# A change to a kernel

A Trainium2 kernel in raw Bass. Each change is traced through the code before it is run; then its result is given, and at the end why.

## The inputs

From the reference program:

~~~python
kernel_name = 'mk_xattn_ffn_d1_seqx_r4_625a29'
~~~

The reference program's inputs, by name, type and shape:

~~~text
x: float32 [4, 1024, 256]
ctx_1024: float32 [4, 154, 256]
L0_xattn_Wq: float32 [256, 256]
L0_xattn_Wk: float32 [256, 256]
L0_xattn_Wv: float32 [256, 256]
L0_xattn_Wp: float32 [256, 256]
L0_xattn_bp: float32 [256]
L0_xattn_ln_g: float32 [16]
L0_xattn_ln_b: float32 [16]
L0_ffn_W_r: float32 [256, 256]
L0_ffn_W_k: float32 [256, 256]
L0_ffn_W_v: float32 [256, 256]
L0_ffn_mu_r: float32 [256]
L0_ffn_mu_k: float32 [256]
~~~

## The kernel

This version passes the check below. Parts that the changes do not touch are left out, as marked.

~~~python
from contextlib import ExitStack
import numpy as np
import concourse.bass as bass
from concourse import mybir
ALU = mybir.AluOpType
ACT = mybir.ActivationFunctionType
F32 = mybir.dt.float32
F32R = mybir.dt.float32r
I32 = mybir.dt.int32
AX_X = mybir.AxisListType.X
P = 128
B, N, C = 4, 1024, 256
M, H, D = 154, 16, 16
SCALE = 8.0 / D
EPS = 1e-5
T = 512
BLOCKS = B * N // T
J = T // P
KC = C // P
G = H // 2
GROUPS = H // 4
M0, M1 = P, M - P
SLOT = 32
KPAD = M + 6
ROW_HI, ROW_HI2, ROW_LO, ROW_ONE, ROW_MAX, ROWS = 0, 32, 64, 96, 98, 102
WQ, WK, WV, WP, FR, FK, FV = range(7)
NW = 7
AUX_MU_R, AUX_MU_K, AUX_G, AUX_B, AUX_BP, AUX_ID = 0, 2, 4, 20, 36, 36 + C
AUX = AUX_ID + P
def wait(eng, sem, value):
    if isinstance(value, int) and value <= 0:
        return
    eng.wait_ge(sem, value)
class Steps:
    def __init__(self, eng, sem, before):
        self.eng, self.sem, self.before, self.n = eng, sem, before, 0
    def then(self, ins):
        self.n += 1
        ins.then_inc(self.sem, 1)
        self.eng.wait_ge(self.sem, self.before + self.n)
def xattn_ffn(nc, x, context, weights, aux, out):
    x_rows = x.rearrange("(t j p) c -> t p j c", j=J, p=P)
    out_rows = out.rearrange("(t j p) c -> t p j c", j=J, p=P)
    with ExitStack() as stack:
        def sb(name, shape, dt=F32):
            return stack.enter_context(nc.sbuf_tensor(name, shape, dt))
        def ps(name, shape):
            return stack.enter_context(nc.psum_tensor(name, shape, F32))
        def sem(name):
            return stack.enter_context(nc.semaphore(name))
# ... lines 51 to 72 left out
        x_in = sb("x_in", [P, 2, J, C])
# ... lines 74 to 92 left out
        on = sb("on", [P, J, C])
# ... lines 94 to 104 left out
        ps_w = ps("ps_w", [P, 2, T])
        def sems(text):
            return [sem(name) for name in text.split()]
        aux_in, wq_in, wkv_in, w_rest_in, cx_in, x_landed, zeroed, centred, w_steps = sems(
            "aux_in wq_in wkv_in w_rest_in cx_in x_landed zeroed centred w_steps")
        kp_ready, kf_copied, v_copied, k0_steps, pk_steps, k_products, k_scaled, k_steps, ks_ready = sems(
            "kp_ready kf_copied v_copied k0_steps pk_steps k_products k_scaled k_steps ks_ready")
        kt_ready, kt_copied, keys_odd = sems("kt_ready kt_copied keys_odd")
        mv1_ready, rs1_ready, xn1_ready, x1t_ready, x1t_copied = sems("mv1_ready rs1_ready xn1_ready x1t_ready x1t_copied")
        q_ready, q_squared, q_steps, qn_ready = sems("q_ready q_squared q_steps qn_ready")
# ... lines 115 to 123 left out
        ln1_steps, ln2_steps, p1_steps, p2_steps, xk_begun, xr_begun, xk_ready, xr_ready = sems(
            "ln1_steps ln2_steps p1_steps p2_steps xk_begun xr_begun xk_ready xr_ready")
        k2_ready, relu_ready, kact_ready = sems("k2_ready relu_ready kact_ready")
        r_ready, tanh_ready, gate_ready, kv2_ready, gated, out_ready, stored, last_ready, last_stored = sems(
            "r_ready tanh_ready gate_ready kv2_ready gated out_ready stored last_ready last_stored")
        ZEROED = 14
        Q_STEPS = 12
        KP_STEPS = 3
        QH, KH = J * H, 2 * H
        UNITS = 2 * J
        EXPS = 5 * GROUPS
        block = stack.enter_context(nc.Block())
        def rounds(eng, one_round):
            one_round(0, 0, 0, False, True)
            with eng.Fori(0, (BLOCKS - 2) // 2) as i:
                one_round(2 * i + 1, i + 1, 1, True, True)
                one_round(2 * i + 2, i + 1, 0, True, True)
            one_round(BLOCKS - 1, B, 1, True, False)
        @block.sync
        def _(sp):
            def load_x(t, par):
                sp.dma_start(x_in[:, par], x_rows[t]).then_inc(x_landed, 16)
            def load_context(b):
                if not (isinstance(b, int) and b == 0):
                    wait(sp, kp_ready, 2 * b)
                sp.dma_start(cx[:, :, 0:M], context[b]).then_inc(cx_in, 16)
            def copy_keys(b):
                wait(sp, o_ready, GROUPS * 2 * b)
                sp.dma_start(kb[0:ROWS, 1].bitcast(F32), kb[0:ROWS, 0].bitcast(F32)).then_inc(keys_odd, 16)
                sp.dma_start(kr[0:ROWS, 1].bitcast(F32), kr[0:ROWS, 0].bitcast(F32)).then_inc(keys_odd, 16)
                sp.dma_start(vm[:, 1], vm[:, 0]).then_inc(keys_odd, 16)
# ... lines 155 to 163 left out
            def place_maxima(t, par, gr):
                wait(sp, ct_copied, GROUPS * t + gr + 1)
                for g in range(2):
                    sp.dma_start(xq[ROW_MAX:ROWS, par, 2 * gr + g, :].bitcast(F32),
                                 ct[4 * g:4 * g + 4, :]).then_inc(max_placed[g], 16)
            def one_round(t, b, par, finish, prepare):
                if prepare:
                    load_x(t + 1, 1 - par)
                    if par == 1:
                        load_context(b)
                if par == 0:
                    copy_keys(b)
                place_maxima(t, par, 1)
                place_maxima(t, par, 2)
                if prepare:
                    stack_queries(t + 1, 1 - par)
                place_maxima(t, par, 3)
                if prepare:
                    place_maxima(t + 1, 1 - par, 0)
            load_x(0, 0)
            sp.dma_start(aux_sb[:, :], aux).then_inc(aux_in, 16)
            sp.wait_ge(zeroed, 1)
            load_context(0)
            stack_queries(0, 0)
# ... lines 188 to 195 left out
        def _(pe):
            reader = [[], []]
            def free(hf):
                for sem_, count in reader[hf]:
                    wait(pe, sem_, count)
            def transpose_tiles(src, hf, done):
                for j in range(J):
                    last = pe.transpose(ps_w[:, hf, P * j:P * j + P], src[:, j, P * hf:P * hf + P], ident)
                last.then_inc(done, 1)
# ... lines 205 to 218 left out
            def x1_transposed(t):
                pe.wait_ge(xn1_ready, t + 1)
                for hf in range(2):
                    free(hf)
                    transpose_tiles(xn, hf, x1t_ready)
                    reader[hf] = [(x1t_copied, 2 * t + hf + 1)]
            def queries(t, hf):
                pe.wait_ge(x1t_copied, 2 * (t + 1))
                free(hf)
                project_rows(x1t, WQ, hf, q_ready)
                reader[hf] = [(q_squared, 2 * t + hf + 1)]
            def q_transposed(t):
                for hf in range(2):
                    free(hf)
                    pe.wait_ge(qn_ready, 2 * (t + 1))
                    transpose_tiles(qn, hf, qt_ready)
                    reader[hf] = [(ql_ready, 2 * t + hf + 1)]
            def keys(b):
                pe.wait_ge(cx_in, 16 * (b + 1))
                for ch in range(2):
                    free(ch)
                    for kc in range(KC):
                        last = pe.matmul(ps_w[:, ch, :], cx[:, kc, P * ch:P * ch + P],
                                         w[:, kc, WK:WV + 1, :].rearrange("p a b -> p (a b)"),
                                         start=(kc == 0), stop=(kc == KC - 1))
                    last.then_inc(kp_ready, 1)
                    reader[ch] = [(v_copied, b + 1)]
# ... lines 246 to 278 left out
            def maxima_transposed(m):
                pe.wait_ge(cs_ready, m + 1)
                for j in range(J):
                    last = pe.transpose(ps_b[0:8, 0, P * j:P * j + P], cs[:, j].rearrange("p g q -> p (g q)"), ident)
                last.then_inc(ct_ready, 1)
# ... lines 284 to 298 left out
            def weigh_values(t, par, gr):
                pe.wait_ge(e_ready, EXPS * t + 5 * gr + 5)
                wait(pe, on_ready, GROUPS * t + gr)
                pe.matmul(ps_o[:, :], vr[:, par, gr, :], e[:, (5 * gr + 4) % 10, :], start=True, stop=False,
                          skip_group_check=True)
                for k in range(4):
                    last = pe.matmul(ps_o[SLOT * k:SLOT * k + SLOT, :], vm[:, par, 4 * gr + k, :],
                                     e[:, (5 * gr + k) % 10, :], start=False, stop=True,
                                     skip_group_check=True)
                last.then_inc(o_ready, 1)
            def values_transposed(t, gr):
                pe.wait_ge(o_copied, GROUPS * t + gr + 1)
                for j in range(J):
                    last = pe.transpose(ps_o[:, P * j:P * j + P], osb[:, P * j:P * j + P], ident)
                last.then_inc(on_t_ready, 1)
            def o_transposed(t):
                pe.wait_ge(on_ready, GROUPS * (t + 1))
                for hf in range(2):
                    pe.wait_ge(gated, 2 * t + hf + 1)
                    transpose_tiles(on, hf, ot_ready)
                    reader[hf] = [(ot_split, 2 * t + hf + 1)]
            def out_projection(t, hf):
                free(hf)
                pe.wait_ge(ot_split, 2 * (t + 1))
                project_parts(ot, qh, wp_high, wp_low, hf, y_ready)
                reader[hf] = [(x2_ready, 2 * t + hf + 1)]
            def x2_transposed(t):
                for hf in range(2):
                    free(hf)
                    pe.wait_ge(xn2_ready, t + 1)
                    transpose_tiles(xn, hf, x2t_ready)
                    reader[hf] = [(x2t_copied, 2 * t + hf + 1)]
            def ffn_keys(t, hf):
                free(hf)
                pe.wait_ge(xk_ready, 2 * (t + 1))
                for kc in range(KC):
                    last = pe.matmul(ps_w[:, hf, :], w[:, kc, FK, P * hf:P * hf + P], xk[:, kc, :],
                                     start=(kc == 0), stop=(kc == KC - 1))
                last.then_inc(k2_ready, 1)
                reader[hf] = [(relu_ready, 2 * t + hf + 1)]
            def ffn_gate(t, hf):
                free(hf)
                pe.wait_ge(xr_ready, 2 * (t + 1))
                project_rows(xr, FR, hf, r_ready)
                reader[hf] = [(tanh_ready, 2 * t + hf + 1)]
            def ffn_values(t, hf):
                free(hf)
                pe.wait_ge(kact_ready, 2 * (t + 1))
                project_rows(xd, FV, hf, kv2_ready)
                reader[hf] = [(gated, 2 * t + hf + 3)]
            def one_round(t, b, par, finish, prepare):
                score_units(t, b, par, 1, 0, 1)
                if finish:
                    o_transposed(t - 1)
                attend(t, par, 0, 3)
                score_units(t, b, par, 1, 2, 3)
                attend(t, par, 4, 4)
                score_units(t, b, par, 1, 4, 5)
                if prepare and par == 1:
                    keys(b)
                elif finish:
                    out_projection(t - 1, 0)
                weigh_values(t, par, 0)
                score_units(t, b, par, 1, 6, 7)
                if prepare and par == 1:
                    out_projection(t - 1, 0)
                if finish:
                    out_projection(t - 1, 1)
                maxima_transposed(GROUPS * t + 1)
                if prepare:
                    x1_transposed(t + 1)
                values_transposed(t, 0)
                score_units(t, b, par, 2, 0, 1)
                if prepare:
                    queries(t + 1, 0)
                attend(t, par, 5, 7)
                if prepare:
                    queries(t + 1, 1)
                score_units(t, b, par, 2, 2, 3)
                attend(t, par, 8, 9)
                score_units(t, b, par, 2, 4, 7)
                weigh_values(t, par, 1)
                maxima_transposed(GROUPS * t + 2)
                if finish:
                    x2_transposed(t - 1)
                values_transposed(t, 1)
                score_units(t, b, par, 3, 0, 1)
                if prepare:
                    q_transposed(t + 1)
                attend(t, par, 10, 13)
                if finish:
                    ffn_keys(t - 1, 0)
                score_units(t, b, par, 3, 2, 3)
                if finish:
                    ffn_keys(t - 1, 1)
                score_units(t, b, par, 3, 4, 5)
                attend(t, par, 14, 14)
                score_units(t, b, par, 3, 6, 7)
                weigh_values(t, par, 2)
                maxima_transposed(GROUPS * t + 3)
                if prepare and par == 1:
                    keys_transposed(b, 0, 3)
                elif finish:
                    ffn_gate(t - 1, 0)
                values_transposed(t, 2)
                if prepare and par == 1:
                    keys_transposed(b, 4, 5)
                    ffn_gate(t - 1, 0)
                if finish:
                    ffn_gate(t - 1, 1)
                if prepare:
                    score_units(t + 1, b, 1 - par, 0, 0, 1)
                attend(t, par, 15, 18)
                if prepare:
                    score_units(t + 1, b, 1 - par, 0, 2, 3)
                attend(t, par, 19, 19)
                if prepare:
                    score_units(t + 1, b, 1 - par, 0, 4, 5)
                if finish:
                    ffn_values(t - 1, 0)
                if prepare:
                    score_units(t + 1, b, 1 - par, 0, 6, 7)
                weigh_values(t, par, 3)
                if prepare:
                    maxima_transposed(GROUPS * (t + 1))
                values_transposed(t, 3)
                if finish:
                    ffn_values(t - 1, 1)
            pe.wait_ge(aux_in, 16)
            x1_transposed(0)
            pe.wait_ge(centred, 1)
            keys(0)
            pe.wait_ge(centred, 2)
            for hf in range(2):
                queries(0, hf)
# ... lines 434 to 437 left out
            pe.wait_ge(wp_split, 1)
            rounds(pe, one_round)
            last = BLOCKS - 1
            o_transposed(last)
            for hf in range(2):
                free(hf)
                out_projection(last, hf)
# ... lines 445 to 452 left out
        def _(act):
# ... lines 454 to 459 left out
            def norm1(t, par):
                normalize_rows(0, t, x_in[:, par], rs1_ready, xn1_ready)
            def norm2(t):
                normalize_rows(1, t, x2, rs2_ready, xn2_ready)
            def x1_copy(t):
                for hf in range(2):
                    act.wait_ge(x1t_ready, 2 * t + hf + 1)
                    nc.scalar.activation(x1t[:, hf, :], ps_w[:, hf, :], ACT.Copy).then_inc(x1t_copied, 1)
            def q_copy(t, hf):
                act.wait_ge(q_ready, 2 * t + hf + 1)
                nc.scalar.activation(qn[:, 2 * hf:2 * hf + 2, :].rearrange("p j c -> p (j c)"),
                                     ps_w[:, hf, :], ACT.Copy)
                nc.scalar.activation(ql[:, hf, :], ps_w[:, hf, :], ACT.Square).then_inc(q_squared, 1)
            def q_high(t):
                for hf in range(2):
                    act.wait_ge(qt_ready, 2 * t + hf + 1)
                    nc.scalar.activation(qh[:, hf, :], ps_w[:, hf, :],
                                         ACT.Copy).then_inc(qh_ready, 1)
# ... lines 478 to 503 left out
            def maxima_copy(m):
                for placed in max_placed:
                    wait(act, placed, 16 * m)
                act.wait_ge(ct_ready, m + 1)
                nc.scalar.activation(ct[:, :], ps_b[0:8, 0, :], ACT.Copy).then_inc(ct_copied, 1)
            def exponentials(t, first, last):
                for n in range(first, last + 1):
                    if n % 5 == 0:
                        wait(act, o_ready, GROUPS * t + n // 5 - 1)
                    act.wait_ge(a_ready, EXPS * t + n + 1)
                    nc.scalar.activation(e[:, n % 10, :], ps_a[:, n % 3, :], ACT.Exp).then_inc(e_ready, 1)
            def o_copy(t, gr):
                act.wait_ge(o_ready, GROUPS * t + gr + 1)
                nc.scalar.activation(osb[:, :], ps_o[:, :], ACT.Copy).then_inc(o_copied, 1)
            def on_copy(t):
                for hf in range(2):
                    act.wait_ge(ot_ready, 2 * t + hf + 1)
                    nc.scalar.activation(ot[:, hf, :], ps_w[:, hf, :], ACT.Copy).then_inc(ot_copied, 1)
# ... lines 522 to 528 left out
            def scale_before(t, par, mixed, begun):
                first = KC if mixed is xr else 0
                act.wait_ge(x2t_copied, 2 * (t + 1))
                for hf in range(2):
                    nc.scalar.activation(mixed[:, hf, :], x2t[:, par, hf, 0:T], ACT.Copy,
                                         scale=rest[:, first + hf:first + hf + 1]).then_inc(begun, 1)
            def ffn_relu(t):
                for hf in range(2):
                    act.wait_ge(k2_ready, 2 * t + hf + 1)
                    nc.scalar.activation(xd[:, hf, :], ps_w[:, hf, :], ACT.Relu).then_inc(relu_ready, 1)
            def ffn_square(t):
                for hf in range(2):
                    act.wait_ge(relu_ready, 2 * t + hf + 1)
                    nc.scalar.activation(xd[:, hf, :], xd[:, hf, :], ACT.Square).then_inc(kact_ready, 1)
            def ffn_tanh(t, hf):
                if hf == 0:
                    wait(act, stored, 16 * (t + 1))
                act.wait_ge(r_ready, 2 * t + hf + 1)
                nc.scalar.activation(rt[:, 2 * hf:2 * hf + 2, :].rearrange("p j c -> p (j c)"),
                                     ps_w[:, hf, :], ACT.Tanh, scale=0.5).then_inc(tanh_ready, 1)
            def ffn_gate(t):
                act.wait_ge(tanh_ready, 2 * (t + 1))
                gate = rt[:, :, :].rearrange("p j c -> p (j c)")
                nc.scalar.activation(gate, gate, ACT.Copy, scale=0.5, bias=0.5).then_inc(gate_ready, 1)
            def one_round(t, b, par, finish, prepare):
                if finish:
                    on_copy(t - 1)
                exponentials(t, 0, 4)
                if prepare and par == 1:
                    keys_copy(b)
                if prepare:
                    norm1(t + 1, 1 - par)
                o_copy(t, 0)
                maxima_copy(GROUPS * t + 1)
                if prepare:
                    x1_copy(t + 1)
                if prepare:
                    q_copy(t + 1, 0)
                exponentials(t, 5, 7)
                if prepare:
                    q_copy(t + 1, 1)
                exponentials(t, 8, 9)
                if finish:
                    norm2(t - 1)
                o_copy(t, 1)
                maxima_copy(GROUPS * t + 2)
                if finish:
                    x2_copy(t - 1, 1 - par)
                    scale_before(t - 1, 1 - par, xk, xk_begun)
                if prepare:
                    q_high(t + 1)
                exponentials(t, 10, 12)
                if finish:
                    scale_before(t - 1, 1 - par, xr, xr_begun)
                exponentials(t, 13, 13)
                if finish:
                    ffn_relu(t - 1)
                exponentials(t, 14, 14)
                if finish:
                    ffn_square(t - 1)
                o_copy(t, 2)
                maxima_copy(GROUPS * t + 3)
                if prepare and par == 1:
                    keys_stacked(b, 0, 5)
                if finish:
                    for hf in range(2):
                        ffn_tanh(t - 1, hf)
                exponentials(t, 15, 17)
                exponentials(t, 18, 19)
                if finish:
                    ffn_gate(t - 1)
                o_copy(t, 3)
                if prepare:
                    maxima_copy(GROUPS * (t + 1))
            act.dma_start(w[:, :, WK:WV + 1, :], weights[:, :, WK:WV + 1, :]).then_inc(wkv_in, 16)
            act.dma_start(w[:, :, WQ, :], weights[:, :, WQ, :]).then_inc(wq_in, 16)
            act.dma_start(w[:, :, WV + 1:NW, :], weights[:, :, WV + 1:NW, :]).then_inc(w_rest_in, 16)
            norm1(0, 0)
            x1_copy(0)
# ... lines 608 to 610 left out
            q_high(0)
            act.wait_ge(w_rest_in, 16)
            nc.scalar.activation(wp_high[:, :, :], w[:, :, WP, :], ACT.Copy).then_inc(w_high, 1)
            keys_stacked(0, 0, 5)
            maxima_copy(0)
            rounds(act, one_round)
            last = BLOCKS - 1
            on_copy(last)
# ... lines 619 to 628 left out
        def _(dve):
            K_STEPS = 2
# ... lines 631 to 634 left out
            def guess(steps, heads_):
                v, h, y, squares = (qst[:, s, heads_] for s in (0, 1, 2, 4))
                steps.then(dve.tensor_scalar(v, squares, 1.0 / D, EPS, ALU.mult, ALU.add))
                dve.tensor_scalar(h, v, -0.5, None, ALU.mult)
                steps.then(dve.tensor_scalar(y.bitcast(I32), v.bitcast(I32), -0.5, float(0x5F3759DF),
                                             ALU.mult, ALU.add))
            def newton(steps, heads_, times):
                h, y, a = (qst[:, s, heads_] for s in (1, 2, 3))
                for _ in range(times):
                    steps.then(dve.tensor_tensor(a, y, y, ALU.mult))
                    steps.then(dve.tensor_tensor(a, a, h, ALU.mult))
                    steps.then(dve.scalar_tensor_tensor(y, a, 1.5, y, ALU.add, ALU.mult))
# ... lines 647 to 652 left out
                for j in range(J):
                    last = dve.bn_aggr(mv[:, which, j, :], st[:, which, j, :])
                last.then_inc(done, 1)
            def norm1_statistics(t, par):
                dve.wait_ge(x_landed, 16 * (t + 1))
                row_statistics(0, t, x_in[:, par], mv1_ready)
            def norm2_statistics(t):
                dve.wait_ge(x2_ready, 2 * (t + 1))
                row_statistics(1, t, x2, mv2_ready)
            def square_sums_q(t, hf):
                dve.wait_ge(q_squared, 2 * t + hf + 1)
                return dve.tensor_reduce(qst[:, 4, 2 * H * hf:2 * H * hf + 2 * H], heads(ql[:, hf, :]), AX_X, ALU.add)
            def square_sums_k(b):
                dve.wait_ge(kf_copied, b + 1)
                return dve.tensor_reduce(qst[:, 4, QH:QH + KH], kt[:, :, :].rearrange("p a (h d) -> p (a h) d", d=D),
                                         AX_X, ALU.add)
            def queries(t):
                for hf in range(2):
                    half = heads(qn[:, 2 * hf:2 * hf + 2, :].rearrange("p j c -> p (j c)"))
                    dve.tensor_tensor(half, half, spread(qst[:, 2, 2 * H * hf:2 * H * hf + 2 * H], 2 * H),
                                      ALU.mult).then_inc(qn_ready, 1)
            def q_low(t):
                for hf in range(2):
                    dve.wait_ge(qh_ready, 2 * t + hf + 1)
                    dve.tensor_tensor(ql[:, hf, :].bitcast(F32R), ps_w[:, hf, :], qh[:, hf, :].bitcast(F32),
                                      ALU.subtract).then_inc(ql_ready, 1)
            def place_values(b):
                wait(dve, o_ready, GROUPS * (2 * b - 1))
                wait(dve, keys_odd, 64 * b)
                dve.wait_ge(kf_copied, b + 1)
                dve.tensor_copy(vm[:, 0, :, 0:D], heads(ps_w[:, 0, C:2 * C]))
                for k in range(4):
                    last = dve.tensor_copy(
                        vr[SLOT * k:SLOT * k + M1, 0, :, SLOT * k:SLOT * k + D],
                        ps_w[0:M1, 1, C:2 * C].rearrange("p (a k d) -> p a k d", k=4, d=D)[:, :, k, :])
                last.then_inc(v_copied, 1)
# ... lines 689 to 710 left out
            def maxima(m, first, last):
                for u in range(first, last + 1):
                    dve.wait_ge(b_ready, UNITS * m + u + 1)
                    dve.tensor_reduce(nmax[:, u // 2, 2 * (u % 2):2 * (u % 2) + 2],
                                      ps_b[:, u % 2, 0:2 * M].rearrange("p (a m) -> p a m", a=2),
                                      AX_X, ALU.max, negate=True).then_inc(b_read, 1)
            def split_maxima(m):
                dve.wait_ge(b_read, UNITS * (m + 1))
                by_head = nmax[:, :, :].rearrange("p j q -> p (j q)")
                high, low = (cs[:, :, :, :].rearrange("p j g (a s) -> p (j g a) s", s=2)[:, :, s] for s in range(2))
                dve.tensor_copy(high.bitcast(F32R), by_head).then_inc(c_steps, 1)
                dve.wait_ge(c_steps, m + 1)
                dve.tensor_tensor(low.bitcast(F32R), by_head, high, ALU.subtract).then_inc(cs_ready, 1)
            def divide(t, gr):
                dve.wait_ge(on_t_ready, GROUPS * t + gr + 1)
                by_slot = ps_o[:, :].rearrange("p (j k d) -> p j k d", k=4, d=SLOT)
                dve.reciprocal(rl[:, :, :], by_slot[:, :, :, D]).then_inc(o_steps, 1)
                dve.wait_ge(o_steps, GROUPS * t + gr + 1)
                dve.tensor_tensor(on[:, :, 4 * D * gr:4 * D * gr + 4 * D].rearrange("p j (k d) -> p j k d", d=D),
                                  by_slot[:, :, :, 0:D], rl[:, :, :].unsqueeze(3).broadcast_to([P, J, 4, D]),
                                  ALU.mult).then_inc(on_ready, 1)
# ... lines 732 to 736 left out
            def residual(t, par, hf):
                if hf == 0:
                    dve.wait_ge(out_ready, 2 * t + 1)
                dve.wait_ge(y_ready, 2 * t + hf + 1)
                dve.tensor_tensor(x2[:, 2 * hf:2 * hf + 2, :].rearrange("p j c -> p (j c)"), ps_w[:, hf, :],
                                  xb[:, par, 2 * hf:2 * hf + 2, :].rearrange("p j c -> p (j c)"),
                                  ALU.add).then_inc(x2_ready, 1)
            def mix(t, par, mixed, begun, done, mu):
                for hf in range(2):
                    dve.wait_ge(begun, 2 * t + hf + 1)
                    dve.scalar_tensor_tensor(mixed[:, hf, :], x2t[:, par, hf, 1:T + 1],
                                             aux_sb[:, mu + hf:mu + hf + 1], mixed[:, hf, :],
                                             ALU.mult, ALU.add).then_inc(done, 1)
            def half_of(ap, hf):
                return ap[:, 2 * hf:2 * hf + 2, :].rearrange("p j c -> p (j c)")
            def gate_values(t, hf):
                dve.wait_ge(gate_ready, t + 1)
                dve.wait_ge(kv2_ready, 2 * t + hf + 1)
                dve.tensor_tensor(half_of(rt, hf), half_of(rt, hf), ps_w[:, hf, :], ALU.mult).then_inc(gated, 1)
            def one_round(t, b, par, finish, prepare):
                new_keys = prepare and par == 1
                m = GROUPS * t + 1
                maxima(m, 0, 1)
                if finish:
                    ot_low(t - 1)
                maxima(m, 2, 5)
                if prepare:
                    norm1_statistics(t + 1, 1 - par)
                if new_keys:
                    place_values(b)
                if finish and not new_keys:
                    residual(t - 1, 1 - par, 0)
                maxima(m, 6, 7)
                split_maxima(m)
                if new_keys:
                    residual(t - 1, 1 - par, 0)
                if finish:
                    residual(t - 1, 1 - par, 1)
                divide(t, 0)
                if finish:
                    norm2_statistics(t - 1)
                maxima(m + 1, 0, 1)
                if prepare:
                    steps = Steps(dve, q_steps, Q_STEPS * (t + 1))
                    if new_keys:
                        square_sums_k(b)
                    square_sums_q(t + 1, 0)
                    maxima(m + 1, 2, 3)
                    steps.then(square_sums_q(t + 1, 1))
                    heads_ = slice(0, QH + KH if new_keys else QH)
                    maxima(m + 1, 4, 5)
                    guess(steps, heads_)
                    maxima(m + 1, 6, 7)
                else:
                    maxima(m + 1, 2, 7)
                split_maxima(m + 1)
                if prepare:
                    newton(steps, heads_, 3)
                    queries(t + 1)
                divide(t, 1)
                if finish:
                    mix(t - 1, 1 - par, xk, xk_begun, xk_ready, AUX_MU_K)
                if prepare:
                    q_low(t + 1)
                maxima(m + 2, 0, 1)
                if finish:
                    mix(t - 1, 1 - par, xr, xr_begun, xr_ready, AUX_MU_R)
                maxima(m + 2, 2, 5)
                if new_keys:
                    stack_keys(b)
                maxima(m + 2, 6, 7)
                split_maxima(m + 2)
                divide(t, 2)
                if prepare:
                    maxima(m + 3, 0, 7)
                    split_maxima(m + 3)
                if finish:
                    gate_values(t - 1, 0)
                divide(t, 3)
                if finish:
                    gate_values(t - 1, 1)
            dve.memset(spare[:, :], 0.0).then_inc(gated, 2)
            norm1_statistics(0, 0)
            for n, (weight, landed) in enumerate(((WK, wkv_in), (WQ, wq_in))):
                dve.wait_ge(landed, 16)
                for kc in range(KC):
                    last = dve.tensor_reduce(wsum[:, n, kc, :], heads(w[:, kc, weight, :]), AX_X, ALU.add)
                last.then_inc(w_steps, 1)
                dve.wait_ge(w_steps, 1 + n)
                for kc in range(KC):
                    last = dve.scalar_tensor_tensor(heads(w[:, kc, weight, :]), spread(wsum[:, n, kc, :], H), -1.0 / D,
# ... lines 828 to 857 left out
            queries(0)
            stack_keys(0)
            q_low(0)
            maxima(0, 0, UNITS - 1)
            split_maxima(0)
            rounds(dve, one_round)
            last = BLOCKS - 1
# ... lines 865 to 875 left out
        def _(pool):
            def rstd(which, t, ready, done, steps_sem):
                pool.wait_ge(ready, t + 1)
                steps = Steps(pool, steps_sem, 2 * t)
                pool.tensor_tensor(nm[:, which, :], mv[:, which, :, 0], minus_one[:, :], ALU.mult)
                steps.then(pool.tensor_tensor(ve[:, which, :], mv[:, which, :, 1], eps[:, :], ALU.add))
                steps.then(pool.tensor_tensor(rs[:, which, :], ve[:, which, :], minus_half[:, :], ALU.pow))
                pool.tensor_tensor(nb[:, which, :], nm[:, which, :], rs[:, which, :], ALU.mult).then_inc(done, 1)
            def with_bias(t, par):
                wait(pool, x2_ready, 2 * (t - 1))
                pool.wait_ge(x_landed, 16 * (t + 1))
                pool.tensor_tensor(xb[:, par], x_in[:, par],
                                   aux_sb[:, AUX_BP:AUX_BP + C].unsqueeze(1).broadcast_to([P, J, C]),
                                   ALU.add).then_inc(xb_ready, 1)
# ... lines 890 to 902 left out
            def output(t):
                for hf in range(2):
                    pool.wait_ge(gated, 2 * t + hf + 3)
                    half = slice(2 * hf, 2 * hf + 2)
                    pool.tensor_tensor(rt[:, half], rt[:, half], x2[:, half], ALU.add).then_inc(out_ready, 1)
                pool.wait_ge(out_ready, 2 * (t + 1) + 1)
                pool.dma_start(out_rows[t], rt[:, :, :]).then_inc(stored, 16)
            def one_round(t, b, par, finish, prepare):
                if prepare:
                    rstd(0, t + 1, mv1_ready, rs1_ready, p1_steps)
                if finish:
                    rstd(1, t - 1, mv2_ready, rs2_ready, p2_steps)
                if prepare and par == 1:
                    scale_keys(b, q_steps, Q_STEPS * (t + 2))
                if prepare:
                    with_bias(t + 1, 1 - par)
                if finish:
                    output(t - 1)
            steps = Steps(pool, zeroed, 0)
            steps.then(pool.memset(cx[:, :, M:2 * P], 0.0))
# ... lines 923 to 937 left out
            pool.dma_start(spare2[:, :], aux[:, 0:2]).then_inc(stored, 16)
            pool.wait_ge(w_steps, 3)
            scale_keys(0, k0_steps, Q_STEPS)
            with_bias(0, 0)
            pool.wait_ge(w_high, 1)
            pool.tensor_tensor(wp_low[:, :, :], w[:, :, WP, :], wp_high[:, :, :].bitcast(F32),
                               ALU.subtract).then_inc(wp_split, 1)
            rounds(pool, one_round)
            rstd(1, BLOCKS - 1, mv2_ready, rs2_ready, p2_steps)
def kernel(x, ctx_1024, L0_xattn_Wq, L0_xattn_Wk, L0_xattn_Wv, L0_xattn_Wp, L0_xattn_bp, L0_xattn_ln_g,
           L0_xattn_ln_b, L0_ffn_W_r, L0_ffn_W_k, L0_ffn_W_v, L0_ffn_mu_r, L0_ffn_mu_k):
# ... lines 949 to 954 left out
    stacked = np.stack([np.asarray(m).T for m in (L0_xattn_Wq, L0_xattn_Wk, L0_xattn_Wv, L0_xattn_Wp,
                                                  L0_ffn_W_r, L0_ffn_W_k, L0_ffn_W_v)])
    arrays = {
        "x": np.ascontiguousarray(np.asarray(x).reshape(B * N, C)),
        "context": np.ascontiguousarray(np.asarray(ctx_1024).reshape(B, M, KC, P).transpose(0, 3, 2, 1)),
        "weights": np.ascontiguousarray(stacked.reshape(NW, KC, P, C).transpose(2, 1, 0, 3)),
        "aux": np.ascontiguousarray(np.concatenate(
# ... lines 962 to 965 left out
    args = [nc.dram_tensor(name, a.shape, mybir.dt.from_np(a.dtype), kind="ExternalInput").ap()
            for name, a in arrays.items()]
    out = nc.dram_tensor("out", (B * N, C), F32, kind="ExternalOutput").ap()
# ... lines 969 to 972 left out
~~~

## The check

Each version is built for the chip and then run in the instruction-level simulator with its race detector on. The run must end, and the outputs must be finite and agree with the reference within bounds. A version can fail by a data race, a semaphore race, a deadlock, NaN or inf, wrong values, a read of memory that it has not written, or a refusal by the build. The simulator fills memory that was never written with NaN and refuses most reads of bytes that still belong to an earlier tile. The race detector takes semaphore waits and drains, with what follows from them, as order. Queue order serves between TensorE's matmuls and transposes, except in the row-tile case below; on another engine it does not order a compute instruction's write after an earlier compute instruction's read, whatever the distance. It also counts as data races, when nothing orders them, two engines on one PSUM bank and 32-partition quadrant, reads included; two matmuls from different row tiles of one tiling mode into one bank and quadrant; and two Pool instructions in which different Q7 cores both read or both write the same 16 partitions, the cores being counted from each operand's start partition. A wait on an engine's compute instruction covers its earlier compute instructions. Most reads of SBUF or PSUM bytes last written under another tensor's name are refused, padding included.

## Change 1, to the kernel above

~~~diff
--- before.py
+++ after.py
@@ -105,10 +105,11 @@
         ps_w = ps("ps_w", [P, 2, T])
         def sems(text):
             return [sem(name) for name in text.split()]
-        aux_in, wq_in, wkv_in, w_rest_in, cx_in, x_landed, zeroed, centred, w_steps = sems(
-            "aux_in wq_in wkv_in w_rest_in cx_in x_landed zeroed centred w_steps")
-        kp_ready, kf_copied, v_copied, k0_steps, pk_steps, k_products, k_scaled, k_steps, ks_ready = sems(
-            "kp_ready kf_copied v_copied k0_steps pk_steps k_products k_scaled k_steps ks_ready")
+        aux_in, wq_in, wkv_in, w_rest_in, cx_in, zeroed, centred, w_steps = sems(
+            "aux_in wq_in wkv_in w_rest_in cx_in zeroed centred w_steps")
+        x_landed = sems("x_landed0 x_landed1")
+        kp_ready, kf_copied, v_copied, k0_steps, k_summed, pk_steps, k_products, k_scaled, k_steps, ks_ready = sems(
+            "kp_ready kf_copied v_copied k0_steps k_summed pk_steps k_products k_scaled k_steps ks_ready")
         kt_ready, kt_copied, keys_odd = sems("kt_ready kt_copied keys_odd")
         mv1_ready, rs1_ready, xn1_ready, x1t_ready, x1t_copied = sems("mv1_ready rs1_ready xn1_ready x1t_ready x1t_copied")
         q_ready, q_squared, q_steps, qn_ready = sems("q_ready q_squared q_steps qn_ready")
@@ -142,7 +143,7 @@
         @block.sync
         def _(sp):
             def load_x(t, par):
-                sp.dma_start(x_in[:, par], x_rows[t]).then_inc(x_landed, 16)
+                sp.dma_start(x_in[:, par], x_rows[t]).then_inc(x_landed[par], 16)
             def load_context(b):
                 if not (isinstance(b, int) and b == 0):
                     wait(sp, kp_ready, 2 * b)
@@ -168,7 +169,7 @@
                                  ct[4 * g:4 * g + 4, :]).then_inc(max_placed[g], 16)
             def one_round(t, b, par, finish, prepare):
                 if prepare:
-                    load_x(t + 1, 1 - par)
+                    load_x(t + 2, par)
                     if par == 1:
                         load_context(b)
                 if par == 0:
@@ -180,7 +181,8 @@
                 place_maxima(t, par, 3)
                 if prepare:
                     place_maxima(t + 1, 1 - par, 0)
-            load_x(0, 0)
+            for t in range(2):
+                load_x(t, t)
             sp.dma_start(aux_sb[:, :], aux).then_inc(aux_in, 16)
             sp.wait_ge(zeroed, 1)
             load_context(0)
@@ -314,7 +316,7 @@
             def o_transposed(t):
                 pe.wait_ge(on_ready, GROUPS * (t + 1))
                 for hf in range(2):
-                    pe.wait_ge(gated, 2 * t + hf + 1)
+                    free(hf)
                     transpose_tiles(on, hf, ot_ready)
                     reader[hf] = [(ot_split, 2 * t + hf + 1)]
             def out_projection(t, hf):
@@ -347,80 +349,80 @@
                 project_rows(xd, FV, hf, kv2_ready)
                 reader[hf] = [(gated, 2 * t + hf + 3)]
             def one_round(t, b, par, finish, prepare):
+                new_keys = prepare and par == 1
+                if finish:
+                    reader[0], reader[1] = [(gated, 2 * t - 1)], [(gated, 2 * t)]
                 score_units(t, b, par, 1, 0, 1)
+                if prepare:
+                    x1_transposed(t + 1)
+                attend(t, par, 0, 3)
                 if finish:
                     o_transposed(t - 1)
-                attend(t, par, 0, 3)
                 score_units(t, b, par, 1, 2, 3)
+                if prepare:
+                    queries(t + 1, 0)
                 attend(t, par, 4, 4)
                 score_units(t, b, par, 1, 4, 5)
-                if prepare and par == 1:
-                    keys(b)
-                elif finish:
-                    out_projection(t - 1, 0)
+                if prepare:
+                    queries(t + 1, 1)
                 weigh_values(t, par, 0)
                 score_units(t, b, par, 1, 6, 7)
-                if prepare and par == 1:
+                if new_keys:
+                    keys(b)
+                maxima_transposed(GROUPS * t + 1)
+                if finish:
                     out_projection(t - 1, 0)
-                if finish:
-                    out_projection(t - 1, 1)
-                maxima_transposed(GROUPS * t + 1)
-                if prepare:
-                    x1_transposed(t + 1)
                 values_transposed(t, 0)
                 score_units(t, b, par, 2, 0, 1)
-                if prepare:
-                    queries(t + 1, 0)
                 attend(t, par, 5, 7)
-                if prepare:
-                    queries(t + 1, 1)
+                if finish:
+                    out_projection(t - 1, 1)
                 score_units(t, b, par, 2, 2, 3)
                 attend(t, par, 8, 9)
-                score_units(t, b, par, 2, 4, 7)
+                score_units(t, b, par, 2, 4, 5)
+                if prepare:
+                    q_transposed(t + 1)
+                score_units(t, b, par, 2, 6, 7)
                 weigh_values(t, par, 1)
                 maxima_transposed(GROUPS * t + 2)
-                if finish:
-                    x2_transposed(t - 1)
                 values_transposed(t, 1)
                 score_units(t, b, par, 3, 0, 1)
-                if prepare:
-                    q_transposed(t + 1)
+                if finish:
+                    x2_transposed(t - 1)
                 attend(t, par, 10, 13)
-                if finish:
-                    ffn_keys(t - 1, 0)
-                score_units(t, b, par, 3, 2, 3)
-                if finish:
-                    ffn_keys(t - 1, 1)
-                score_units(t, b, par, 3, 4, 5)
+                score_units(t, b, par, 3, 2, 5)
                 attend(t, par, 14, 14)
                 score_units(t, b, par, 3, 6, 7)
                 weigh_values(t, par, 2)
                 maxima_transposed(GROUPS * t + 3)
-                if prepare and par == 1:
-                    keys_transposed(b, 0, 3)
-                elif finish:
-                    ffn_gate(t - 1, 0)
+                if finish:
+                    ffn_keys(t - 1, 0)
                 values_transposed(t, 2)
-                if prepare and par == 1:
-                    keys_transposed(b, 4, 5)
-                    ffn_gate(t - 1, 0)
-                if finish:
-                    ffn_gate(t - 1, 1)
-                if prepare:
+                if finish:
+                    ffn_keys(t - 1, 1)
+                if new_keys:
+                    keys_transposed(b, 0, 5)
+                if prepare and not new_keys:
                     score_units(t + 1, b, 1 - par, 0, 0, 1)
                 attend(t, par, 15, 18)
+                if finish:
+                    ffn_gate(t - 1, 0)
+                if new_keys:
+                    score_units(t + 1, b, 1 - par, 0, 0, 1)
                 if prepare:
                     score_units(t + 1, b, 1 - par, 0, 2, 3)
                 attend(t, par, 19, 19)
                 if prepare:
                     score_units(t + 1, b, 1 - par, 0, 4, 5)
                 if finish:
-                    ffn_values(t - 1, 0)
+                    ffn_gate(t - 1, 1)
                 if prepare:
                     score_units(t + 1, b, 1 - par, 0, 6, 7)
                 weigh_values(t, par, 3)
                 if prepare:
                     maxima_transposed(GROUPS * (t + 1))
+                if finish:
+                    ffn_values(t - 1, 0)
                 values_transposed(t, 3)
                 if finish:
                     ffn_values(t - 1, 1)
@@ -438,6 +440,7 @@
             pe.wait_ge(wp_split, 1)
             rounds(pe, one_round)
             last = BLOCKS - 1
+            reader[0], reader[1] = [(gated, 2 * last + 1)], [(gated, 2 * last + 2)]
             o_transposed(last)
             for hf in range(2):
                 free(hf)
@@ -551,51 +554,49 @@
                 gate = rt[:, :, :].rearrange("p j c -> p (j c)")
                 nc.scalar.activation(gate, gate, ACT.Copy, scale=0.5, bias=0.5).then_inc(gate_ready, 1)
             def one_round(t, b, par, finish, prepare):
+                new_keys = prepare and par == 1
+                if prepare:
+                    x1_copy(t + 1)
+                exponentials(t, 0, 3)
                 if finish:
                     on_copy(t - 1)
-                exponentials(t, 0, 4)
-                if prepare and par == 1:
+                if prepare:
+                    q_copy(t + 1, 0)
+                exponentials(t, 4, 4)
+                if prepare:
+                    q_copy(t + 1, 1)
+                o_copy(t, 0)
+                if new_keys:
                     keys_copy(b)
-                if prepare:
-                    norm1(t + 1, 1 - par)
-                o_copy(t, 0)
                 maxima_copy(GROUPS * t + 1)
-                if prepare:
-                    x1_copy(t + 1)
-                if prepare:
-                    q_copy(t + 1, 0)
-                exponentials(t, 5, 7)
-                if prepare:
-                    q_copy(t + 1, 1)
-                exponentials(t, 8, 9)
-                if finish:
-                    norm2(t - 1)
+                exponentials(t, 5, 9)
+                if prepare:
+                    q_high(t + 1)
                 o_copy(t, 1)
                 maxima_copy(GROUPS * t + 2)
                 if finish:
+                    norm2(t - 1)
                     x2_copy(t - 1, 1 - par)
                     scale_before(t - 1, 1 - par, xk, xk_begun)
-                if prepare:
-                    q_high(t + 1)
                 exponentials(t, 10, 12)
                 if finish:
                     scale_before(t - 1, 1 - par, xr, xr_begun)
-                exponentials(t, 13, 13)
-                if finish:
-                    ffn_relu(t - 1)
-                exponentials(t, 14, 14)
-                if finish:
-                    ffn_square(t - 1)
+                exponentials(t, 13, 14)
                 o_copy(t, 2)
                 maxima_copy(GROUPS * t + 3)
-                if prepare and par == 1:
+                if finish:
+                    ffn_relu(t - 1)
+                    ffn_square(t - 1)
+                if new_keys:
                     keys_stacked(b, 0, 5)
-                if finish:
-                    for hf in range(2):
-                        ffn_tanh(t - 1, hf)
-                exponentials(t, 15, 17)
-                exponentials(t, 18, 19)
-                if finish:
+                exponentials(t, 15, 18)
+                if finish:
+                    ffn_tanh(t - 1, 0)
+                exponentials(t, 19, 19)
+                if prepare:
+                    norm1(t + 2, par)
+                if finish:
+                    ffn_tanh(t - 1, 1)
                     ffn_gate(t - 1)
                 o_copy(t, 3)
                 if prepare:
@@ -612,6 +613,7 @@
             act.wait_ge(w_rest_in, 16)
             nc.scalar.activation(wp_high[:, :, :], w[:, :, WP, :], ACT.Copy).then_inc(w_high, 1)
             keys_stacked(0, 0, 5)
+            norm1(1, 1)
             maxima_copy(0)
             rounds(act, one_round)
             last = BLOCKS - 1
@@ -653,8 +655,8 @@
                 for j in range(J):
                     last = dve.bn_aggr(mv[:, which, j, :], st[:, which, j, :])
                 last.then_inc(done, 1)
-            def norm1_statistics(t, par):
-                dve.wait_ge(x_landed, 16 * (t + 1))
+            def norm1_statistics(t, par, loads):
+                dve.wait_ge(x_landed[par], 16 * loads)
                 row_statistics(0, t, x_in[:, par], mv1_ready)
             def norm2_statistics(t):
                 dve.wait_ge(x2_ready, 2 * (t + 1))
@@ -759,56 +761,60 @@
                 maxima(m, 0, 1)
                 if finish:
                     ot_low(t - 1)
-                maxima(m, 2, 5)
-                if prepare:
-                    norm1_statistics(t + 1, 1 - par)
-                if new_keys:
-                    place_values(b)
-                if finish and not new_keys:
-                    residual(t - 1, 1 - par, 0)
+                maxima(m, 2, 3)
+                if prepare:
+                    steps = Steps(dve, q_steps, Q_STEPS * (t + 1))
+                    square_sums_q(t + 1, 0)
+                maxima(m, 4, 5)
+                if prepare:
+                    steps.then(square_sums_q(t + 1, 1))
                 maxima(m, 6, 7)
                 split_maxima(m)
                 if new_keys:
+                    place_values(b)
+                    square_sums_k(b).then_inc(k_summed, 1)
+                    dve.wait_ge(k_summed, b)
+                if prepare:
+                    heads_ = slice(0, QH + KH if new_keys else QH)
+                    guess(steps, heads_)
+                    newton(steps, heads_, 2)
+                maxima(m + 1, 0, 1)
+                if prepare:
+                    newton(steps, heads_, 1)
+                    queries(t + 1)
+                if finish:
                     residual(t - 1, 1 - par, 0)
+                divide(t, 0)
+                maxima(m + 1, 2, 3)
                 if finish:
                     residual(t - 1, 1 - par, 1)
-                divide(t, 0)
+                maxima(m + 1, 4, 5)
                 if finish:
                     norm2_statistics(t - 1)
-                maxima(m + 1, 0, 1)
-                if prepare:
-                    steps = Steps(dve, q_steps, Q_STEPS * (t + 1))
-                    if new_keys:
-                        square_sums_k(b)
-                    square_sums_q(t + 1, 0)
-                    maxima(m + 1, 2, 3)
-                    steps.then(square_sums_q(t + 1, 1))
-                    heads_ = slice(0, QH + KH if new_keys else QH)
-                    maxima(m + 1, 4, 5)
-                    guess(steps, heads_)
-                    maxima(m + 1, 6, 7)
-                else:
-                    maxima(m + 1, 2, 7)
+                maxima(m + 1, 6, 7)
                 split_maxima(m + 1)
                 if prepare:
-                    newton(steps, heads_, 3)
-                    queries(t + 1)
+                    q_low(t + 1)
                 divide(t, 1)
+                maxima(m + 2, 0, 1)
                 if finish:
                     mix(t - 1, 1 - par, xk, xk_begun, xk_ready, AUX_MU_K)
-                if prepare:
-                    q_low(t + 1)
-                maxima(m + 2, 0, 1)
+                maxima(m + 2, 2, 5)
                 if finish:
                     mix(t - 1, 1 - par, xr, xr_begun, xr_ready, AUX_MU_R)
-                maxima(m + 2, 2, 5)
+                maxima(m + 2, 6, 7)
+                split_maxima(m + 2)
                 if new_keys:
                     stack_keys(b)
-                maxima(m + 2, 6, 7)
-                split_maxima(m + 2)
                 divide(t, 2)
-                if prepare:
-                    maxima(m + 3, 0, 7)
+                if prepare and not new_keys:
+                    norm1_statistics(t + 2, par, b + 1 + (par == 0))
+                if prepare:
+                    maxima(m + 3, 0, 3)
+                if new_keys:
+                    norm1_statistics(t + 2, par, b + 1 + (par == 0))
+                if prepare:
+                    maxima(m + 3, 4, 7)
                     split_maxima(m + 3)
                 if finish:
                     gate_values(t - 1, 0)
@@ -816,7 +822,7 @@
                 if finish:
                     gate_values(t - 1, 1)
             dve.memset(spare[:, :], 0.0).then_inc(gated, 2)
-            norm1_statistics(0, 0)
+            norm1_statistics(0, 0, 1)
             for n, (weight, landed) in enumerate(((WK, wkv_in), (WQ, wq_in))):
                 dve.wait_ge(landed, 16)
                 for kc in range(KC):
@@ -858,6 +864,7 @@
             queries(0)
             stack_keys(0)
             q_low(0)
+            norm1_statistics(1, 1, 1)
             maxima(0, 0, UNITS - 1)
             split_maxima(0)
             rounds(dve, one_round)
@@ -881,9 +888,9 @@
                 steps.then(pool.tensor_tensor(ve[:, which, :], mv[:, which, :, 1], eps[:, :], ALU.add))
                 steps.then(pool.tensor_tensor(rs[:, which, :], ve[:, which, :], minus_half[:, :], ALU.pow))
                 pool.tensor_tensor(nb[:, which, :], nm[:, which, :], rs[:, which, :], ALU.mult).then_inc(done, 1)
-            def with_bias(t, par):
+            def with_bias(t, par, loads):
                 wait(pool, x2_ready, 2 * (t - 1))
-                pool.wait_ge(x_landed, 16 * (t + 1))
+                pool.wait_ge(x_landed[par], 16 * loads)
                 pool.tensor_tensor(xb[:, par], x_in[:, par],
                                    aux_sb[:, AUX_BP:AUX_BP + C].unsqueeze(1).broadcast_to([P, J, C]),
                                    ALU.add).then_inc(xb_ready, 1)
@@ -908,14 +915,13 @@
                 pool.wait_ge(out_ready, 2 * (t + 1) + 1)
                 pool.dma_start(out_rows[t], rt[:, :, :]).then_inc(stored, 16)
             def one_round(t, b, par, finish, prepare):
-                if prepare:
-                    rstd(0, t + 1, mv1_ready, rs1_ready, p1_steps)
                 if finish:
                     rstd(1, t - 1, mv2_ready, rs2_ready, p2_steps)
                 if prepare and par == 1:
                     scale_keys(b, q_steps, Q_STEPS * (t + 2))
                 if prepare:
-                    with_bias(t + 1, 1 - par)
+                    with_bias(t + 1, 1 - par, b + 1)
+                    rstd(0, t + 2, mv1_ready, rs1_ready, p1_steps)
                 if finish:
                     output(t - 1)
             steps = Steps(pool, zeroed, 0)
@@ -938,10 +944,11 @@
             pool.dma_start(spare2[:, :], aux[:, 0:2]).then_inc(stored, 16)
             pool.wait_ge(w_steps, 3)
             scale_keys(0, k0_steps, Q_STEPS)
-            with_bias(0, 0)
+            with_bias(0, 0, 1)
             pool.wait_ge(w_high, 1)
             pool.tensor_tensor(wp_low[:, :, :], w[:, :, WP, :], wp_high[:, :, :].bitcast(F32),
                                ALU.subtract).then_inc(wp_split, 1)
+            rstd(0, 1, mv1_ready, rs1_ready, p1_steps)
             rounds(pool, one_round)
             rstd(1, BLOCKS - 1, mv2_ready, rs2_ready, p2_steps)
 def kernel(x, ctx_1024, L0_xattn_Wq, L0_xattn_Wk, L0_xattn_Wv, L0_xattn_Wp, L0_xattn_bp, L0_xattn_ln_g,
@@ -955,7 +962,7 @@
     stacked = np.stack([np.asarray(m).T for m in (L0_xattn_Wq, L0_xattn_Wk, L0_xattn_Wv, L0_xattn_Wp,
                                                   L0_ffn_W_r, L0_ffn_W_k, L0_ffn_W_v)])
     arrays = {
-        "x": np.ascontiguousarray(np.asarray(x).reshape(B * N, C)),
+        "x": np.concatenate([np.asarray(x).reshape(B * N, C), np.zeros((T, C), np.float32)]),
         "context": np.ascontiguousarray(np.asarray(ctx_1024).reshape(B, M, KC, P).transpose(0, 3, 2, 1)),
         "weights": np.ascontiguousarray(stacked.reshape(NW, KC, P, C).transpose(2, 1, 0, 3)),
         "aux": np.ascontiguousarray(np.concatenate(
~~~

### Trace

1. Hunks in order.
 - Semaphores: `x_landed` becomes a pair, one per parity; `k_summed` is new.
 - SP: round t issues `load_x(t + 2, par)`; two loads are preissued.
 - PE: `o_transposed` uses `free(hf)`; the round sets `reader` to `gated` counts; the uses of the two `ps_w` banks are reordered.
 - ACT: `norm1` runs one block further ahead; copies of `ps_w` are reordered.
 - DVE: `norm1_statistics` takes a load count and runs for t+2; Newton, `place_values`, residuals and q work move.
 - Pool: `with_bias` precedes `rstd(0, t + 2)`; the prelude gains `rstd(0, 1)`.
 - Host: `x` gains 512 zero rows.

2. Bounds. BLOCKS = 8. The last preparing round is t=6, loading block 8. `x` is now 4608 rows, so `x_rows` has blocks 0..8. The zero block has variance 0, and `rstd` adds `eps` before `pow`, so it stays finite. Its `xn` is never transposed, since round 7 has no `prepare`. Closed.

3. Load counts. `with_bias(t+1, 1-par, b+1)`: t=0 b=0, block 1, load 1 of parity 1; t=1 b=1, block 2, load 2 of parity 0; t=2 b=1, block 3, load 2; t=3 b=2, block 4, load 3. All agree. `norm1_statistics(t+2, par, b+1+(par==0))`: t=0 gives 2 for block 2; t=1 gives 2 for block 3; t=2 gives 3 for block 4; t=6 b=3 gives 5 for block 8. All agree.

4. Does `load_x(t+2, par)` overwrite `x_in[:, par]` while block t is still read? `load_x` has no wait of its own. SP ended round t-1 with `place_maxima(t, par, 0)`, which waits `ct_copied >= 4t+1`, that is ACT's `maxima_copy(4t)`. ACT's `norm1(t)` and `norm1(t+1)` precede that copy. The Pool reader is `with_bias(t)` in Pool round t-1, followed there by `rstd(0, t+1)`. `norm1(t+1)` is handed `rs1_ready` (`normalize_rows` is partly left out, but that argument is its input), so `ct_copied` covers `with_bias(t)`. The DVE statistics precede `rstd` through `mv1_ready`. For t=0 the prelude has `with_bias(0,0,1)`, `rstd(0,1)`, `norm1(1,1)`, `maxima_copy(0)`. SP's prelude `place_maxima(0,0,0)` would lie in left-out lines; no round issues it. The same chain puts load k before load k+1 on one semaphore, which answers the Trainium skill's warning that, with two DMAs in flight on one semaphore, a wait for 16·(k+1) can pass before DMA k has fully landed. Closed by `rstd(0, t + 2, ...)` standing after `with_bias`.

5. `xn` is shared by norm1 and norm2. Round t: `x1_copy(t+1)` waits `x1t_ready`, then `norm2(t-1)` overwrites; `x2_copy` follows `x2_transposed`, then `norm1(t+2)` overwrites. Round 0 has no norm2, and `norm1(2)` follows `x1_copy(1)`. Prelude `norm1(1,1)` follows `x1_copy(0)`. In round 7 `norm2(6)` follows `norm1(8)`; `rs2_ready` descends from round 7's `on_copy(6)`, later on ACT than `norm1(8)`. Closed.

6. Single buffers `mv[:,0]`, `rs[:,0]`, `nb[:,0]`. DVE writes statistics of t+2 after `square_sums_q(t+1)`, whose `q_squared` follows `queries(t+1)`, `x1_copy(t+1)`, `norm1(t+1)` and so `rstd(0,t+1)`. Pool then waits `mv1_ready >= t+3` before rewriting `rs`, so ACT's read is also behind it. `p1_steps` starts at 2t per call, calls 0,1,2,... in order. Closed.

7. Does setting `reader` to `gated` lose a wait? Round t sets 2t-1 and 2t; `ffn_values(t-2, hf)` had set 2(t-2)+hf+3, the same. At t=1 the values 1 and 2 are met by the memset, while the last user in round 0 was `q_transposed(1)` with reader `ql_ready`. PE ended round 0 with `maxima_transposed(4)`, waiting `cs_ready >= 5`; on DVE that `split_maxima` follows `q_low(1)`, which itself waited on `q_high`. So both readers are finished. Epilogue: 15 and 16 match `ffn_values(6)`. Closed.

8. `ps_w` chain, t=3 (new keys): x1 waits gated 5,6; o_transposed waits `x1t_copied`; queries wait `ot_split`; `keys` waits `q_squared`; out_projection waits `v_copied`, after `kf_copied`; q_transposed waits `x2_ready`; x2_transposed waits `ql_ready`; ffn_keys waits `x2t_copied`; `keys_transposed` is left out; ffn_gate uses `free`; ffn_values waits `tanh_ready`. Each half is one bank, and it is waits such as these that keep two engines from using it unordered within the printed part.

9. `qh` serves q_high and, by `project_parts(ot, qh, ...)`, the output projection. ACT's q_high(t+1) waits `qt_ready`, and PE issues both out_projections before q_transposed; the Trainium skill states that matmuls complete in program order. The read is finished. `on`: `divide(t,0)` comes after `ot_low(t-1)`, itself behind the transposes (`ot_low` is left out; `out_projection` and `ot_split` show its product).

10. DVE arithmetic order. `Steps` counts 1 + 2 + 2*3 + 1*3 = 12 = Q_STEPS. `square_sums_k` now follows the counted step and gets `k_summed`, with waits 1,2,3 at b=1,2,3; the prelude's square sum is in unchanged lines. `steps.then(square_sums_q(t+1,1))` covers half 0. `guess` reads behind both waits. Closed.

11. Is there a cycle early in the round? ACT `x1_copy`, exps 0..3, `on_copy`, `q_copy(0)`, exp 4, `q_copy(1)`, `o_copy`, `keys_copy`; PE issues x1, attend 0..3, o_transposed, queries 0, attend 4, queries 1, weigh, keys. Same order. DVE: maxima 0-1, ot_low, 2-3, sums 0, 4-5, sums 1, 6-7 match PE. `place_values` needs only kf_copied and older counts, then PE's out_projection(0) proceeds. DVE's m+1 maxima 0-1 stand before residual 0, and PE's score pair 0-1 needs no residual. out_projection(1) precedes PE's pair 2-3; DVE reads 2-3 after residual 0 and before residual 1, so PE meets no wait on residual 1 before q_transposed. No cycle.

12. Late round, new keys. DVE `stack_keys` precedes divide 2; Pool's scale_keys stands before `rstd(0,t+2)`, so Pool does not block on later statistics first. PE: attend 15..18, ffn_gate 0, scores; ACT: exps 15..18, tanh 0, exp 19 (attend 19 after score pair 2-3, which needs DVE maxima 0-1, before the statistics). `norm1(t+2)` needs DVE statistics after maxima 0-3 and Pool's `with_bias(t+1)`, which needs `x2_ready >= 2t`, already done. Then tanh 1, gate, `o_copy(3)`, PE `ffn_values`, DVE `gate_values(0)`, divide 3. `ffn_values(0)` stands before values_transposed 3, and DVE wants it in that order. Pool `output(t-1)` is last. No cycle.

13. Prelude: Pool waits `w_high`, which ACT issues before `norm1(1,1)`; DVE's `norm1_statistics(1,1,1)` comes after `q_low(0)` and before `maxima(0,...)`. ACT's `maxima_copy(0)` is after. No cycle in the printed lines.

14. Weighing: no fault found. The riskiest new access is the DMA of block t+2 into `x_in[:, par]`, closed by the chain `with_bias(t)` → `rstd(0,t+1)` → `norm1(t+1)` → `ct_copied`. The left-out key helpers, `keys_transposed` and `keys_stacked`, keep their order between ffn_keys and the gate. The forecast is a pass, with residual doubt in the left-out helpers.

Verdict before the run: it passes the check (chance of passing: 82 in 100).

### Result

The version passed the check.

## Why change 1 passed

A near version failed with a semaphore race:

~~~text
SemaphoreRace: DVE (I-2589) waits for semaphore $105 x_landed >= 16, which can be met by SP (I-52) (incremented it to 16) and also by SP (I-53) (incremented it to 32): on hardware the wait may pass after either.
~~~

From that version to this one:

~~~diff
--- before.py
+++ after.py
@@ -106,6 +106,7 @@
         def sems(text):
             return [sem(name) for name in text.split()]
-        aux_in, wq_in, wkv_in, w_rest_in, cx_in, x_landed, zeroed, centred, w_steps = sems(
-            "aux_in wq_in wkv_in w_rest_in cx_in x_landed zeroed centred w_steps")
+        aux_in, wq_in, wkv_in, w_rest_in, cx_in, zeroed, centred, w_steps = sems(
+            "aux_in wq_in wkv_in w_rest_in cx_in zeroed centred w_steps")
+        x_landed = sems("x_landed0 x_landed1")
         kp_ready, kf_copied, v_copied, k0_steps, k_summed, pk_steps, k_products, k_scaled, k_steps, ks_ready = sems(
             "kp_ready kf_copied v_copied k0_steps k_summed pk_steps k_products k_scaled k_steps ks_ready")
@@ -143,5 +144,5 @@
         def _(sp):
             def load_x(t, par):
-                sp.dma_start(x_in[:, par], x_rows[t]).then_inc(x_landed, 16)
+                sp.dma_start(x_in[:, par], x_rows[t]).then_inc(x_landed[par], 16)
             def load_context(b):
                 if not (isinstance(b, int) and b == 0):
@@ -655,6 +656,6 @@
                     last = dve.bn_aggr(mv[:, which, j, :], st[:, which, j, :])
                 last.then_inc(done, 1)
-            def norm1_statistics(t, par):
-                dve.wait_ge(x_landed, 16 * (t + 1))
+            def norm1_statistics(t, par, loads):
+                dve.wait_ge(x_landed[par], 16 * loads)
                 row_statistics(0, t, x_in[:, par], mv1_ready)
             def norm2_statistics(t):
@@ -808,9 +809,9 @@
                 divide(t, 2)
                 if prepare and not new_keys:
-                    norm1_statistics(t + 2, par)
+                    norm1_statistics(t + 2, par, b + 1 + (par == 0))
                 if prepare:
                     maxima(m + 3, 0, 3)
                 if new_keys:
-                    norm1_statistics(t + 2, par)
+                    norm1_statistics(t + 2, par, b + 1 + (par == 0))
                 if prepare:
                     maxima(m + 3, 4, 7)
@@ -822,5 +823,5 @@
                     gate_values(t - 1, 1)
             dve.memset(spare[:, :], 0.0).then_inc(gated, 2)
-            norm1_statistics(0, 0)
+            norm1_statistics(0, 0, 1)
             for n, (weight, landed) in enumerate(((WK, wkv_in), (WQ, wq_in))):
                 dve.wait_ge(landed, 16)
@@ -864,5 +865,5 @@
             stack_keys(0)
             q_low(0)
-            norm1_statistics(1, 1)
+            norm1_statistics(1, 1, 1)
             maxima(0, 0, UNITS - 1)
             split_maxima(0)
@@ -888,7 +889,7 @@
                 steps.then(pool.tensor_tensor(rs[:, which, :], ve[:, which, :], minus_half[:, :], ALU.pow))
                 pool.tensor_tensor(nb[:, which, :], nm[:, which, :], rs[:, which, :], ALU.mult).then_inc(done, 1)
-            def with_bias(t, par):
+            def with_bias(t, par, loads):
                 wait(pool, x2_ready, 2 * (t - 1))
-                pool.wait_ge(x_landed, 16 * (t + 1))
+                pool.wait_ge(x_landed[par], 16 * loads)
                 pool.tensor_tensor(xb[:, par], x_in[:, par],
                                    aux_sb[:, AUX_BP:AUX_BP + C].unsqueeze(1).broadcast_to([P, J, C]),
@@ -920,5 +921,5 @@
                     scale_keys(b, q_steps, Q_STEPS * (t + 2))
                 if prepare:
-                    with_bias(t + 1, 1 - par)
+                    with_bias(t + 1, 1 - par, b + 1)
                     rstd(0, t + 2, mv1_ready, rs1_ready, p1_steps)
                 if finish:
@@ -944,5 +945,5 @@
             pool.wait_ge(w_steps, 3)
             scale_keys(0, k0_steps, Q_STEPS)
-            with_bias(0, 0)
+            with_bias(0, 0, 1)
             pool.wait_ge(w_high, 1)
             pool.tensor_tensor(wp_low[:, :, :], w[:, :, WP, :], wp_high[:, :, :].bitcast(F32),
~~~

The easiest place to break was the early load. `for t in range(2): load_x(t, t)` puts two DMAs in flight, and nothing orders one landing before the other. The line that keeps this right is `.then_inc(x_landed[par], 16)`, with waits such as `dve.wait_ge(x_landed[par], 16 * loads)`.

The near version counted both loads on one `x_landed`. Its message says the DVE wait for 16 can be met by I-52 or by I-53, likely the loads of blocks 0 and 1. So the statistics of block 0 could start on block 1's arrival. The message shows that on one shared semaphore a wait for one of two unordered loads can be met by either, and the Trainium skill's page on DMA advises the cure used here: one semaphore per in-flight slot, not one per stream.

Within one parity the loads are serial. SP reaches `load_x(t + 2, par)` after `place_maxima(t, par, 0)`, whose `ct_copied` wait follows `norm1(t+1)`. That follows `rstd(0, t+1)`, which stands after `with_bias(t)` on Pool. Both waits on the earlier load are therefore done before the next increment is issued, and the buffer has been read. In the kernel before change 1 a single semaphore served, because only one load was issued ahead.

The trace in hindsight. The forecast was right. Step 4 decided it: it orders each parity's loads through `ct_copied` and ties the semaphore pair to the skill's warning; step 3 supports it with load counts, recounted as 2, 2, 3 for blocks 2, 3, 4 and 5 for block 8. Step 10's 1 + 2 + 6 + 3 = 12 also holds. Step 7 has one slip: PE's round 0 ends with `values_transposed(0, 3)`, which stands after `maxima_transposed(4)`. Its conclusion still holds, because the `cs_ready` wait comes before round 1 either way.

Steps 4 (the first `place_maxima`, `normalize_rows`), 8 (`keys_transposed`), 9 (`ot_low`) and 14 rested partly on left-out lines. The pass settles those doubts for the simulator only; the chip is not run.

To carry over. When a change issues a second DMA that is ordered neither after the first one's landing nor after the waits on it, and a wait is meant for one of the two alone, check that each in-flight buffer has its own semaphore, recount the per-buffer loads in every wait, and trace that the next load into a buffer follows every read of the last.
